# A change to a kernel

A Trainium2 kernel in raw Bass. Each change is traced through the code before it is run; then its result is given, and at the end why.

## The inputs

From the reference program:

~~~python
kernel_name = 'mk_recurrent_d1_jaxref_r8_281d79'
~~~

The reference program's inputs, by name, type and shape:

~~~text
L0_attn_x: float32 [16, 256, 128]
L0_attn_Wq: float32 [128, 128]
L0_attn_Aq: float32 [128, 8]
L0_attn_Bq: float32 [8, 128]
L0_attn_Wk: float32 [128, 128]
L0_attn_Ak: float32 [128, 8]
L0_attn_Bk: float32 [8, 128]
L0_attn_Wv: float32 [128, 128]
L0_attn_Av: float32 [128, 8]
L0_attn_Bv: float32 [8, 128]
L0_attn_Wp: float32 [128, 128]
L0_ffn_W1: float32 [8, 128, 512]
L0_ffn_b1: float32 [8, 512]
L0_ffn_W2: float32 [8, 512, 128]
L0_ffn_b2: float32 [8, 128]
L0_ffn_Wr: float32 [128, 8]
L0_ffn_br: float32 [8]
~~~

## The kernel

This version passes the check below. Parts that the changes do not touch are left out, as marked.

~~~python
from contextlib import ExitStack
import numpy as np
import concourse.bass as bass
import concourse.mybir as mybir
F32 = mybir.dt.float32
BF16 = mybir.dt.bfloat16
I32 = mybir.dt.int32
U32 = mybir.dt.uint32
ALU = mybir.AluOpType
ACT = mybir.ActivationFunctionType
AX = mybir.AxisListType
P = 128
NB, T, D = 16, 256, 128
NT = NB * T // P
H, DH = 16, 8
NP = H // 2
BLK = 64
NBLK = T // BLK
RANK = 8
LORA_SCALE = 16 / RANK
E, HID = 8, 512
VL = BLK
NC_H = HID // P
W2, NB1, CROW = HID, HID + NC_H * D, HID + NC_H * D + NC_H
WB = CROW + D
SLOT_TILES = (NB * T + E * (P - 1)) // P
SLOT_ROWS = (SLOT_TILES + 3) // 4 * 4
EPS = 1e-5
LN_GROUPS = (slice(0, 4), slice(4, 16), slice(16, NT))
NEG = -1e30
PLACES_BOTH = ((2,), (5,), ())
PLACES_Q = ((0, 1), (3,), (4,))
PLACES_K = ((3, 4), (0,), (1,))
COPIES = [len(both) + len(q) + len(k) for both, q, k in zip(PLACES_BOTH, PLACES_Q, PLACES_K)]
PART_BUFS = 4
ROW_STEP = 8
CONST_SLOT, MAX_SLOT = 6, 7
FIRST_MAX, MAX_STEP = ROW_STEP + MAX_SLOT, 2 * ROW_STEP
MAX_PARTS = 4
HALF = 64
STACKS = 4
XT = ((0, 1), (1, 2)) + tuple((b, b + 2) for b in range(2, NB, 2))
NX = len(XT)
XT_OF = {b: m for m, (b0, b1) in enumerate(XT) for b in range(b0, b1)}
NORM_VEC, NORM_ACT = (0, 1), (2, 4, 5)
NORM_POOL = tuple(n for n in range(NT) if n not in NORM_VEC + NORM_ACT)
UNITS = ([(3, (p, p + 1)) for p in range(0, NP, 2)] + [(2, (p, p + 1)) for p in range(0, NP, 2)]
         + [(1, tuple(range(p, p + 4))) for p in (0, 4)] + [(0, tuple(range(NP)))])
NU = len(UNITS)
GROUPS = ((0, 1), (2, 3), (4, 5), (6, 7), (8, 9), (10,))
NG = len(GROUPS)
BURSTS = ((0, 1, 2, 3), (4, 5, 6, 7), (8, 9, 10))
NPV = len(BURSTS)
BURST_OF = {u: n for n, units in enumerate(BURSTS) for u in units}
BURST_AT = {2: (0, 0), 4: (0, 1), 0: (1, 2)}
PROBS = 8
AHEAD = 4
TURN_O, PROJECT, TURN_MAX, TURN_BACK, VALUES_OF, OUT = 1, 1, 2, 3, 3, 4
ROWS_TURN = 3 * NG + 1
TILE_OFFSETS = (1, 2, 4, 5)
TURNS = [ROWS_TURN + t // 4 * NG + TILE_OFFSETS[t % 4] for t in range(SLOT_TILES + 1)]
PLACES = [divmod(g, NG) for g in TURNS]
TILES_AT = {place: (t,) for t, place in enumerate(PLACES)}
QUADS = (SLOT_TILES + 3) // 4
ROWS_PLACE = divmod(ROWS_TURN, NG)
TURN_AT = {PLACES[4 * q - 2]: q for q in range(1, QUADS)} | {ROWS_PLACE: 0}
FETCH_AT = {divmod(ROWS_TURN - 3 + n, NG): (2 * n, 2 * n + 1) for n in range(4)}
FETCH_AT |= {divmod(TURNS[t - 8] + (1 if TURNS[t - 8] % NG == 0 else 0), NG): (t,) for t in range(8, SLOT_TILES)}
EXPERT_AT = {(0, g): g for g in range(NG)} | {(1, 1): 6, (1, 2): 7}
KEEP_ROWS_AT = {(0, 1): 0, (0, 2): 1, (0, 4): 2, (1, 2): 3}
K_ON_ACT = 2
CROW_AT = (1, 4)
CROW_SPREAD_AT = (1, 5)
FIRST_WEIGHTS_AT = (2, 5)
XT_AT = {(0, g): (g + 3,) for g in range(2, 6)}
LOGITS_AT = {divmod(g + 1, NG): ms for (_, g), ms in XT_AT.items()}
CHOOSE_AT, COUNT_AT, RANK_AT, SLOTS_AT = (1, 0), (1, 1), (1, 2), (1, 3)
TILE_HOT_AT = (1, 4)
ROW_HOT_AT = {(1, 5): 0, (2, 0): 1, (2, 1): 2, (2, 2): 3}
IDS_AT, TILE_EXPERTS_AT = (2, 3), (2, 4)
PROJECT_FIRST = {6: 2, 8: 3}
TURN_FIRST = {(0, 4): 2, (0, 7): 3, (0, 9): 4}
LOGITS_FIRST = {(0, 3): 0, (0, 5): 1, (0, 7): 2, (0, 9): 3, (1, 0): 4}
MOMENTS_FIRST = {(0, u): 13 + u for u in range(3, NU)} | {(1, u): 24 + u for u in range(8)}
MAX_FIRST = (1, 2)
CHUNK = 4
CHUNKS = NT // CHUNK
FIRST_LOAD = TURNS[-1] + 2
LOAD_AT = {divmod(FIRST_LOAD + c, NG): c for c in range(CHUNKS)}
GATE_AT = {divmod(FIRST_LOAD + 2 + c, NG): c for c in range(CHUNKS)}
PRODUCT_AT = {divmod(i * NG + g + 1, NG): c for (i, g), c in GATE_AT.items()}
GATED_AT = {max(divmod(i * NG + g + 1, NG), (2 * c + 3, 0)): c for (i, g), c in PRODUCT_AT.items() if c < CHUNKS - 1}
POOL_ADDS = 4
STORE_AT = {divmod(i * NG + g + 2, NG): c for (i, g), c in GATED_AT.items()}
def bank_uses():
    vec, act = [], []
    for b in range(2):
        act.append(("xT", b))
        vec.append(("qk", b))
    act.append(("v", 0))
    for b in range(2):
        for u in range(NU):
            vec.append(("max", b, u))
            if b == 0 and u in PROJECT_FIRST:
                vec.append(("qk", PROJECT_FIRST[u]))
            if (b, u) in TURN_FIRST:
                act.append(("xT", TURN_FIRST[b, u]))
            if (b, u) in LOGITS_FIRST:
                vec.append(("logits", LOGITS_FIRST[b, u]))
            if (b, u) == MAX_FIRST:
                act.append(("nmax", 0))
    for i in range(NB):
        for g, units in enumerate(GROUPS):
            for u in units:
                act.append(("scores", i, u))
                if i + 2 < NB:
                    vec.append(("max", i + 2, u))
            act += [("xT", m) for m in XT_AT.get((i, g), ())]
            vec += [("logits", m) for m in LOGITS_AT.get((i, g), ())]
            if i > 0 and g == TURN_O:
                vec.append(("o_tok", i - 1))
            if i + AHEAD < NB and g == PROJECT:
                vec.append(("qk", i + AHEAD))
            if i + 1 < NB and g == TURN_MAX:
                act.append(("nmax", i + 1))
            if i > 0 and g == TURN_BACK:
                act.append(("o2T", i - 1))
            if i + 1 < NB and g == VALUES_OF:
                act.append(("v", i + 1))
            if i > 0 and g == OUT:
                act.append(("s", i - 1))
            if (i, g) == COUNT_AT:
                act.append(("counts",))
            if (i, g) == RANK_AT:
                vec.append(("rank",))
            if (i, g) == IDS_AT:
                vec.append(("ids",))
            if (i, g) == CROW_AT:
                vec.append(("crow",))
            if (i, g) == CROW_SPREAD_AT:
                vec += [("crow", 0), ("crow", 1)]
            if (i, g) in TURN_AT:
                act.append(("rows", TURN_AT[i, g]))
            for t in TILES_AT.get((i, g), ()):
                if t < SLOT_TILES:
                    vec.append(("hidden", t))
                if t > 0:
                    vec.append(("y", t - 1))
    vec.append(("o_tok", NB - 1))
    act += [("o2T", NB - 1), ("s", NB - 1)]
    return {key: (n % 4, n // 4) for n, key in enumerate(vec)}, {key: (n % 3, n // 3) for n, key in enumerate(act)}
VEC, ACTS = bank_uses()
def program(nc, x, w_dense, lora, br, b1, w_experts, const_f32, const_bf16, const_rows, zero_rows, out):
    x_tiles = x.rearrange("b (j p) d -> p (b j) d", p=P)
    out_tiles = out.rearrange("b (j p) d -> p (b j) d", p=P)
    xn_dram = nc.dram_tensor("normalised_rows", [NT * P, D], F32).ap()
    xn_tiles = xn_dram.rearrange("(n p) d -> p n d", p=P)
    y_dram = nc.dram_tensor("expert_rows", [(NT + SLOT_ROWS) * P, D], F32).ap()
    y_tiles = y_dram[0:NT * P].rearrange("(n p) d -> p n d", p=P)
    const_bf16, const_rows, zero_rows = (a.bitcast(BF16) for a in (const_bf16, const_rows, zero_rows))
    ctx = ExitStack()
    with ctx:
        def sb(name, shape, dt=F32):
            return ctx.enter_context(nc.sbuf_tensor(name, shape, dt))
        def sem(name):
            return ctx.enter_context(nc.semaphore(name))
        banks = [ctx.enter_context(nc.psum_tensor(f"bank{i}", [P, 512], F32)) for i in range(8)]
        vec_bank, act_bank, pv_bank = banks[0:4], banks[4:7], banks[7]
        cf = sb("cf", [P, 2 * P + 64 + NT + SLOT_ROWS + E])
        ident_f = cf[:, 0:P]
# ... lines 171 to 189 left out
        wp_sb = dense[:, 3 * P:4 * P]
# ... lines 191 to 203 left out
        x_all = sb("x_all", [P, NT, D])
# ... lines 205 to 233 left out
        oT = sb("oT", [P, 512])
        rz = sb("rz", [P, 2 * H])
        o_tok = sb("o_tok", [P, 2, D])
        o2T = sb("o2T", [P, 2 * P])
# ... lines 238 to 250 left out
        y_tok = xn_all
# ... lines 252 to 261 left out
        S = {n: sem(n) for n in names}
        vec_full, vec_empty = ([sem(f"vec_{n}{k}") for k in range(4)] for n in ("full", "empty"))
        act_full, act_empty = ([sem(f"act_{n}{k}") for k in range(3)] for n in ("full", "empty"))
        def wait(eng, name, value):
            if value > 0:
                eng.wait_ge(S[name], value)
        def lens(unit):
            n, pairs = UNITS[unit]
            return n, pairs, BLK * (n + 1)
        def wait_vec_full(eng, *key):
            k, use = VEC[key]
            eng.wait_ge(vec_full[k], use + 1)
            return vec_bank[k], vec_empty[k]
        def wait_act_full(eng, *key):
            k, use = ACTS[key]
            eng.wait_ge(act_full[k], use + 1)
            return act_bank[k], act_empty[k]
        def wait_vec_emptied(eng, *key):
            k, use = VEC[key]
            eng.wait_ge(vec_empty[k], use + 1)
        def wait_act_emptied(eng, *key):
            k, use = ACTS[key]
            eng.wait_ge(act_empty[k], use + 1)
        def store_q(eng, b, part):
            eng.wait_ge(S[f"part{part + 1}_done"], b + 1)
            for c in PLACES_Q[part]:
                eng.dma_start(q_all[c::ROW_STEP, b % STACKS], parts[:, b % PART_BUFS, part, 0]).then_inc(S[f"q{part + 1}_out{b % PART_BUFS}"], 16)
        def store_k(eng, b, part):
            eng.wait_ge(S[f"part{part + 1}_done"], b + 1)
            for c in PLACES_K[part]:
                eng.dma_start(k_all[c::ROW_STEP, b % STACKS], parts[:, b % PART_BUFS, part, 1]).then_inc(S[f"q{part + 1}_out{b % PART_BUFS}"], 16)
        def load_const_rows(eng, c, s0, s1):
            for j in range(2):
                eng.dma_start(qk_all[CONST_SLOT + j::ROW_STEP, s0:s1].rearrange("x b p s t -> x b (p s t)"),
                              const_rows[j].unsqueeze(1).to_broadcast([P // ROW_STEP, s1 - s0, 2 * NP * T])).then_inc(S[f"const_rows{c}"], 16)
        block = ctx.enter_context(nc.Block())
        @block.sync
        def _(sp):
            def load_x(c, n0, n1):
                sp.dma_start(x_all[:, n0:n1, :], x_tiles[:, n0:n1, :]).then_inc(S[f"x_in{c}"], 16)
            load_x(0, 0, 4)
            sp.dma_start(cf[:, 0:P], const_f32[:, 0:P]).then_inc(S["ident_in"], 16)
# ... lines 304 to 307 left out
            def clear_max_rows(b):
                wait_act_emptied(sp, "scores", b - STACKS, NU - 1)
                sp.dma_start(q_all[FIRST_MAX::MAX_STEP, b % STACKS], zero_rows.rearrange("x (p t) -> x p t", p=NP)).then_inc(S[f"max_zeroed{b % 2}"], 16)
            def store_both(b, part):
                sp.wait_ge(S[f"part{part + 1}_done"], b + 1)
                for c in PLACES_BOTH[part]:
                    sp.dma_start(qk_all[c::ROW_STEP, b % STACKS].rearrange("x p s t -> x p (s t)"),
                                 parts[:, b % PART_BUFS, part].rearrange("p s t -> p (s t)")).then_inc(S[f"q{part + 1}_out{b % PART_BUFS}"], 16)
            def load_max_rows(b):
                wait_act_emptied(sp, "nmax", b)
                sp.dma_start(q_all[FIRST_MAX::MAX_STEP, b % STACKS], nmaxT[b % 2][:, :]).then_inc(S[f"max_in{b % 2}"], 16)
            def keep_rows(c):
                if c == 0:
                    sp.wait_ge(S["xn_vec"], len(NORM_VEC))
                    sp.wait_ge(S["xn_act"], len(NORM_ACT))
                sp.wait_ge(S["xn_pool"], len([n for n in NORM_POOL if n < 8 * (c + 1)]))
                sp.dma_start(xn_tiles[:, 8 * c:8 * (c + 1), :], xn_all[:, 8 * c:8 * (c + 1), :]).then_inc(S["rows_kept"], 16)
# ... lines 325 to 337 left out
            def load_expert(e):
                sp.dma_start(w_all[:, e, 0:NB1], w_experts[e]).then_inc(S["experts_in"], 16)
            def load_y(c):
                if c == 0:
                    for r in range(3):
                        sp.wait_ge(S[f"y_out{r}"], 16 * (SLOT_TILES // 3))
                tiles = slice(CHUNK * c, CHUNK * (c + 1))
                sp.dma_start(y_tok[:, tiles, :], y_tiles[:, tiles, :]).then_inc(S[f"gathered{c}"], 16)
            def store_out(c):
                if c < POOL_ADDS:
                    sp.wait_ge(S["added"], c + 1)
                else:
                    sp.wait_ge(S["added_vec"], c + 1 - POOL_ADDS)
                tiles = slice(CHUNK * c, CHUNK * (c + 1))
                sp.dma_start(out_tiles[:, tiles, :], y_tok[:, tiles, :]).then_inc(S["stored"], 16)
            for i in range(NB):
                for g in range(NG):
# ... lines 355 to 365 left out
                        if i + 1 < NB:
                            load_max_rows(i + 1)
                    if i > 0 and g == TURN_MAX + 2 and i + 3 < NB:
                        store_q(sp, i + 3, 2)
                        store_k(sp, i + 3, 2)
                    if (i, g) in EXPERT_AT:
                        load_expert(EXPERT_AT[i, g])
                    if (i, g) in KEEP_ROWS_AT:
                        keep_rows(KEEP_ROWS_AT[i, g])
                    if (i, g) in LOAD_AT:
                        load_y(LOAD_AT[i, g])
                    if (i, g) in STORE_AT:
                        store_out(STORE_AT[i, g])
            for c in range(CHUNKS - 1):
                if c not in STORE_AT.values() or [at for at, n in STORE_AT.items() if n == c][0] >= (NB, 0):
                    store_out(c)
            sp.wait_ge(S["added_vec"], CHUNKS - POOL_ADDS)
            sp.dma_start(out_tiles[:, NT - 4:NT - 2, :], y_tok[:, NT - 4:NT - 2, :]).then_inc(S["stored"], 16)
            sp.wait_ge(S["last_done"], 1)
            sp.dma_start(out_tiles[:, NT - 2:NT, :], y_tok[:, NT - 2:NT, :]).then_inc(S["stored"], 16)
            sp.wait_ge(S["stored"], (CHUNKS + 1) * 16)
        @block.gpsimd
        def _(pool):
            pool.memset(eps[:, :], EPS)
            pool.memset(zeros[:, :], 0.0).then_inc(S["zero_src"], 1)
            for r in range(2):
                pool.memset(v_diag[r][:, :, :, :], 0.0).then_inc(S["vd_zero"], 1)
            pool.memset(b1_flat[:, E * NC_H * E:], 0.0).then_inc(S["b1_pad"], 1)
            for r in range(2):
                pool.memset(nmax[r][:, :, :, :], 0.0).then_inc(S["nmax_zero"], 1)
            def third_part(b):
                r = b % PART_BUFS
                wait(pool, f"q3_out{r}", 16 * COPIES[2] * (b // PART_BUFS))
                pool.wait_ge(S["part2_done"], b + 1)
                pool.tensor_tensor(parts[:, r, 2], rem[:, b % 2], parts[:, r, 1], ALU.subtract).then_inc(S["part3_done"], 1)
            def normalise(n):
                pool.tensor_scalar(xn_all[:, n, :], x_all[:, n, :], rstd[:, n:n + 1], nmr[:, n:n + 1], ALU.mult, ALU.add).then_inc(S["xn_pool"], 1)
            def fetch_rows(t):
                q = t // 4
# ... lines 405 to 411 left out
            def tile_numbers():
                pool.wait_ge(S["tile_place_done"], 1)
                pool.tensor_tensor(tile_hot[:, :, 1, :], tile_hot[:, :, 1, :], tile_ids.unsqueeze(2).to_broadcast([P, NT, SLOT_ROWS]),
                                   ALU.mult).then_inc(S["tile_hot_done"], 1)
            def scatter_y(t):
                wait_vec_emptied(pool, "y", t)
                if t == 0:
                    pool.wait_ge(S["tokens_done"], 1)
                pool.indirect_dma_start(y_dram[:, :], bass.IndirectOffsetOnAxis(token_of[:, t:t + 1], axis=0),
                                        y_slot[:, t % 3, :], None).then_inc(S[f"y_out{t % 3}"], 16)
            def add_x(c):
                pool.wait_ge(S["gated_done"], c + 1)
                tiles = slice(CHUNK * c, CHUNK * (c + 1))
                pool.tensor_tensor(y_tok[:, tiles, :], y_tok[:, tiles, :], x_all[:, tiles, :], ALU.add).then_inc(S["added"], 1)
            pool.wait_ge(S["nmr_done"], 1)
            normalise(3)
            pool.wait_ge(S["vd_zero"], 2)
            pool.wait_ge(S["constants_in"], 16)
            for r in range(2):
                pool.tensor_copy(v_halves[r][:, :, :, DH], of_half.unsqueeze(1).to_broadcast([P, NBLK * NP, 2])).then_inc(S["vd_one"], 1)
            third_part(0)
            third_part(1)
# ... lines 434 to 459 left out
        def _(act):
# ... lines 461 to 465 left out
            def deviation(group):
                g = LN_GROUPS[group]
                act.wait_ge(S["var_done"], group + 1)
                act.activation(ln[:, 4, g], ln[:, 3, g], ACT.Sqrt, bias=eps[:, :], scale=1.0 / D).then_inc(S["std_done"], 1)
            def normalise(n):
                act.wait_ge(S["nmr_done"], 1 if n < 4 else 2)
                act.activation(xn_all[:, n, :], x_all[:, n, :], ACT.Identity, bias=nmr[:, n:n + 1], scale=rstd[:, n:n + 1]).then_inc(S["xn_act"], 1)
            def keep_xT(m):
                b0, b1 = XT[m]
                bank, emptied = wait_act_full(act, "xT", m)
                act.activation(xnT_all[:, b0:b1, :].rearrange("p b t -> p (b t)"), bank[:, 0:(b1 - b0) * T], ACT.Copy).then_inc(emptied, 1)
            def first_part(b):
                r = b % PART_BUFS
                bank, _ = wait_vec_full(act, "qk", b)
                wait(act, f"q1_out{r}", 16 * COPIES[0] * (b // PART_BUFS))
                act.activation(parts[:, r, 0], bank[:, :].rearrange("p (s t) -> p s t", s=2), ACT.Copy).then_inc(S["part1_done"], 1)
            def second_part(b):
                r = b % PART_BUFS
                wait_vec_emptied(act, "qk", b)
                wait(act, f"q2_out{r}", 16 * COPIES[1] * (b // PART_BUFS))
                act.activation(parts[:, r, 1], rem[:, b % 2], ACT.Copy).then_inc(S["part2_done"], 1)
            def keep_v(b):
                wait(act, "pv_ps", (b - 1) * NPV)
                bank, emptied = wait_act_full(act, "v", b)
                for a in range(2):
# ... lines 491 to 495 left out
            def max_rows(b):
                r = b % 2
                wait(act, f"max_in{r}", 16 * (b // 2))
                bank, emptied = wait_act_full(act, "nmax", b)
                act.activation(nmaxT[r][:, :], bank[0:2 * MAX_PARTS * NP, 0:T], ACT.Copy).then_inc(emptied, 1)
            def counts():
                bank, emptied = wait_act_full(act, "counts")
                act.activation(tile_counts[:, :, :], bank[:, 0:2].unsqueeze(2).to_broadcast([P, 2, P]), ACT.Copy).then_inc(emptied, 1)
            act.dma_start(br_sb[:, :], br.partition_broadcast(P)).then_inc(S["br_in"], 16)
            deviation(0)
# ... lines 506 to 533 left out
            act.activation(ln[:, 7, 0:1], ln[:, 4, 0:1], ACT.Exp, scale=-1.0)
            def out_o2T(b):
                bank, emptied = wait_act_full(act, "o2T", b)
                if b > 0:
                    wait_act_full(act, "s", b - 1)
                act.activation(o2T[:, :], bank[:, 0:2 * P], ACT.Copy).then_inc(emptied, 1)
            def out_s(b):
                bank, emptied = wait_act_full(act, "s", b)
                act.activation(s_all[:, 2 * b:2 * b + 2, :], bank[:, 0:2 * D].rearrange("p (j d) -> p j d", d=D), ACT.Copy, scale=0.5).then_inc(emptied, 1)
            def gate_tanh(c):
                tiles = slice(CHUNK * c, CHUNK * (c + 1))
                act.wait_ge(S[f"gathered{c}"], 16)
                wait(act, "gate_done", c - 1)
                act.activation(gate_e[c % 2], y_tok[:, tiles, :], ACT.Tanh, scale=0.5).then_inc(S["tanh_done"], 1)
            def turn_rows(q):
                bank, emptied = wait_act_full(act, "rows", q)
                tiles = min(4, SLOT_TILES - 4 * q)
                act.activation(xsT_slot[:, q % 2, 0:tiles, :].rearrange("p j k -> p (j k)"), bank[:, 0:tiles * P], ACT.Copy).then_inc(emptied, 1)
            def copy_weights(t):
                e = act.value_load(tile_expert[0:1, t:t + 1], min_val=0, max_val=E - 1)
                if t >= 3:
                    wait_vec_emptied(act, "y", t - 3)
                act.activation(w_slot[t % 3], w_all[:, bass.ds(e, 1), :].rearrange("p o f -> p (o f)"), ACT.Copy).then_inc(S["w_done"], 1)
            def keep_crow():
                bank, emptied = wait_vec_full(act, "crow")
                act.activation(crow_sb[:, :], bank[:, 0:D], ACT.Copy).then_inc(emptied, 1)
            def spread_crow(h):
                bank, emptied = wait_vec_full(act, "crow", h)
                act.activation(w_all[:, 4 * h:4 * h + 4, CROW:WB], bank[:, :].rearrange("p (e d) -> p e d", d=D), ACT.Copy).then_inc(emptied, 1)
            def keep_o(b):
                act.wait_ge(S["pv_ps"], (b + 1) * NPV)
                if b > 0:
                    wait_vec_full(act, "o_tok", b - 1)
                act.activation(oT[:, :], pv_bank[:, :], ACT.Copy).then_inc(S["oT_done"], 1)
            for i in range(NB):
                for g, units in enumerate(GROUPS):
                    for u in units:
                        n, pairs, ln_u = lens(u)
                        w, m = ln_u * len(pairs), i * NU + u
                        if m >= PROBS:
                            act.wait_ge(S["pv_ps"], (m - PROBS) // NU * NPV + BURST_OF[(m - PROBS) % NU] + 1)
                        bank, emptied = wait_act_full(act, "scores", i, u)
                        act.activation(probs[:, m % PROBS, 0:w], bank[:, 0:w], ACT.Exp).then_inc(emptied, 1)
                    if i > 0 and g == 0:
                        keep_o(i - 1)
                    if i + AHEAD < NB:
                        if g == PROJECT:
                            first_part(i + AHEAD)
                        if g == PROJECT + 1:
                            second_part(i + AHEAD)
                    if i + 1 < NB and g == TURN_MAX:
                        max_rows(i + 1)
                    if i > 0 and g == TURN_BACK:
                        out_o2T(i - 1)
                    if i + 1 < NB and g == VALUES_OF:
                        keep_v(i + 1)
                    if i > 0 and g == OUT:
                        out_s(i - 1)
                    if (i, g) == FIRST_WEIGHTS_AT:
                        act.wait_ge(S["tile_expert_done"], 1)
                        act.wait_ge(S["b1_done"], 1)
                        act.wait_ge(S["experts_in"], 16 * E)
                        wait_vec_full(act, "ids")
                        copy_weights(0)
                    for m in XT_AT.get((i, g), ()):
                        keep_xT(m)
                    if (i, g) == COUNT_AT:
                        counts()
                    if (i, g) == CROW_AT:
                        keep_crow()
                    if (i, g) == CROW_SPREAD_AT:
                        spread_crow(0)
                        spread_crow(1)
                    if (i, g) in TURN_AT:
                        turn_rows(TURN_AT[i, g])
                    for t in TILES_AT.get((i, g), ()):
                        if t + 1 < SLOT_TILES:
                            copy_weights(t + 1)
                    if (i, g) in GATE_AT:
                        gate_tanh(GATE_AT[i, g])
            keep_o(NB - 1)
            out_o2T(NB - 1)
        @block.vector
        def _(dve):
            seq = [0]
            def then(ins):
                seq[0] += 1
                ins.then_inc(S["dve_seq"], 1)
                dve.wait_ge(S["dve_seq"], seq[0])
            def moments(c, n0, n1):
                dve.wait_ge(S[f"x_in{c}"], 16)
                for n in range(n0, n1):
                    last = dve.bn_stats(stats[:, n, :], x_all[:, n, :])
                return last
            def unit_max(b, u):
                n, pairs, ln_u = lens(u)
                bank, emptied = wait_vec_full(dve, "max", b, u)
                dve.tensor_reduce(row_max[b % 2][:, n, pairs[0]:pairs[-1] + 1],
                                  bank[:, 0:ln_u * len(pairs)].rearrange("p (c k) -> p c k", k=ln_u), AX.X, ALU.max).then_inc(emptied, 1)
            def between(group, k):
                if group == 1 and k in (1, 4, 7):
                    unit_max(0, k // 3)
                if group == 2 and k in (1, 4, 7):
                    unit_max(1, 8 + k // 3)
            def follow(ins, group, k):
                seq[0] += 1
                ins.then_inc(S["dve_seq"], 1)
                between(group, k)
                dve.wait_ge(S["dve_seq"], seq[0])
            def statistics(group):
# ... lines 644 to 648 left out
                follow(dve.tensor_tensor(ln[:, 1, g], ln[:, 1, g], ln[:, 1, g], ALU.mult), group, 0)
                dve.scalar_tensor_tensor(ln[:, 3, g], ln[:, 1, g], 0.25 * D, ln[:, 2, g], ALU.mult, ALU.add).then_inc(S["var_done"], 1)
                between(group, 1)
                dve.wait_ge(S["var_done"], group + 1)
# ... lines 653 to 658 left out
                follow(dve.tensor_tensor(rstd[:, g], ln[:, 5, g], ln[:, 6, g], ALU.mult), group, 7)
                dve.scalar_tensor_tensor(nmr[:, g], ln[:, 0, g], -0.5, rstd[:, g], ALU.mult, ALU.mult).then_inc(S["nmr_done"], 1)
                dve.wait_ge(S["nmr_done"], group + 1)
            def normalise(n):
                dve.tensor_scalar(xn_all[:, n, :], x_all[:, n, :], rstd[:, n:n + 1], nmr[:, n:n + 1], ALU.mult, ALU.add).then_inc(S["xn_vec"], 1)
            def remainder(b):
                r = b % 2
                bank, emptied = wait_vec_full(dve, "qk", b)
                dve.wait_ge(S["part1_done"], b + 1)
                wait(dve, "part3_done", b - 1)
                dve.tensor_tensor(rem[:, r], bank[:, :].rearrange("p (s t) -> p s t", s=2), parts[:, b % PART_BUFS, 0], ALU.subtract).then_inc(emptied, 1)
# ... lines 670 to 679 left out
            then(last)
            dve.tensor_scalar(w_eff[:, 0, :], w_eff[:, 0, :], float(DH) ** -0.5, None, ALU.mult).then_inc(S["w_eff_done"], 1)
            moments(1, 4, 8)
            remainder(0)
# ... lines 684 to 687 left out
            def max_parts(b, n):
                r = b % 2
                if n == 0:
# ... lines 691 to 694 left out
                    dve.wait_ge(S["nmax_zero"], 2)
                    dve.tensor_scalar(nmax[r][:, :, 0, :], row_max[r][:, :, :], -1.0, None, ALU.mult).then_inc(S["nmax1"], 1)
                if n == 1:
                    dve.wait_ge(S["nmax1"], b + 1)
                    dve.scalar_tensor_tensor(nmax_rem[:, :, :], row_max[r][:, :, :], -1.0, nmax[r][:, :, 0, :],
                                             ALU.mult, ALU.subtract).then_inc(S["nmax_r"], 1)
                if n == 2:
                    dve.wait_ge(S["nmax_r"], b + 1)
# ... lines 703 to 709 left out
            def keep_logits(m):
# ... lines 711 to 716 left out
                dve.tensor_tensor(logits[:, tiles, :], bank[:, 0:2 * (b1 - b0) * E].rearrange("p (n e) -> p n e", e=E),
                                  br_sb[:, :].unsqueeze(1).to_broadcast([P, 2 * (b1 - b0), E]), ALU.add).then_inc(emptied, 1)
            def choose():
                for m in range(NX):
# ... lines 721 to 724 left out
                then(dve.tensor_reduce(r32[:, 1, :], m3[0], AX.X, ALU.min))
                dve.tensor_tensor(onehot_b[:, :, :], iota3, r32[:, 1, :].unsqueeze(2).to_broadcast(shape), ALU.is_equal).then_inc(S["onehot_done"], 1)
            def maxima_between(i, g, k):
                if k < len(GROUPS[g]):
                    unit_max(i + 2, GROUPS[g][k])
            def chained(ins, at, k):
                seq[0] += 1
                ins.then_inc(S["dve_seq"], 1)
                maxima_between(*at, k)
                dve.wait_ge(S["dve_seq"], seq[0])
# ... lines 735 to 743 left out
            def token_slots():
                bank, emptied = wait_vec_full(dve, "rank")
                dve.tensor_tensor(m3[1], bank[:, 0:NT * E].rearrange("p (n e) -> p n e", e=E),
                                  r8[:, 4, :].unsqueeze(1).to_broadcast(shape), ALU.add).then_inc(emptied, 1)
                wait_vec_emptied(dve, "rank")
                then(dve.tensor_tensor(m3[2], m3[1], onehot_b[:, :, :], ALU.mult))
# ... lines 750 to 752 left out
                then(dve.tensor_copy(r32[:, 4, :], r32i[:, 1, :]))
                dve.scalar_tensor_tensor(r32[:, 5, :], r32[:, 4, :], -float(P), r32[:, 3, :], ALU.mult, ALU.add).then_inc(S["slots_done"], 1)
                dve.wait_ge(S["slots_done"], 1)
            def tile_onehot():
                hot = [P, NT, SLOT_ROWS]
                then(dve.tensor_tensor(tile_hot[:, :, 1, :], iota_slot.unsqueeze(1).to_broadcast(hot),
                                       r32[:, 4, :].unsqueeze(2).to_broadcast(hot), ALU.is_equal))
                dve.tensor_scalar(tile_hot[:, :, 0, :], tile_hot[:, :, 1, :], place1, None, ALU.mult).then_inc(S["tile_place_done"], 1)
            def row_onehot(c):
                for n in range(8 * c, 8 * (c + 1)):
                    last = dve.tensor_scalar(row_hot[:, n, :], iota_row, r32[:, 5, n:n + 1], None, ALU.is_equal)
                last.then_inc(S["row_hot_done"], 1)
            def keep_ids():
                bank, emptied = wait_vec_full(dve, "ids")
                then(dve.tensor_copy(r40[:, 0, :], bank[:, 0:SLOT_ROWS]))
                dve.scalar_tensor_tensor(r40[:, 1, :], bank[:, SLOT_ROWS:2 * SLOT_ROWS], float(P), r40[:, 0, :], ALU.mult, ALU.add).then_inc(emptied, 1)
                wait_vec_emptied(dve, "ids")
                dve.tensor_scalar(from_row[:, :], r40[:, 1, :], -1.0, 0.0, ALU.add, ALU.max).then_inc(S["rows_done"], 1)
                then(dve.scalar_tensor_tensor(r40[:, 0, :], r40[:, 1, :], 0.0, spare_ids, ALU.is_equal, ALU.mult))
                dve.scalar_tensor_tensor(token_of[:, :], r40[:, 1, :], -1.0, r40[:, 0, :], ALU.add, ALU.add).then_inc(S["tokens_done"], 1)
            def tile_experts():
                te_shape = [1, SLOT_TILES, E]
                chained(dve.tensor_tensor(te_cmp[:, :, :], iota_tile.unsqueeze(2).to_broadcast(te_shape),
                                          r8[0:1, 2, :].unsqueeze(1).to_broadcast(te_shape), ALU.is_ge), TILE_EXPERTS_AT, 0)
                chained(dve.tensor_reduce(te_f[:, 0, :], te_cmp[:, :, :], AX.X, ALU.add), TILE_EXPERTS_AT, 1)
                then(dve.tensor_scalar(te_f[:, 1, :], te_f[:, 0, :], float(E - 1), None, ALU.min))
                dve.tensor_copy(tile_expert[:, :], te_f[:, 1, :]).then_inc(S["tile_expert_done"], 1)
            def bias_columns():
                dve.wait_ge(S["b1_in"], 16)
                dve.tensor_scalar(w_all[:, :, NB1:CROW], b1_sb[:, :, :], -1.0, None, ALU.mult).then_inc(S["b1_done"], 1)
                then(dve.tensor_scalar(b1_cols, b1_sb[:, :, :].unsqueeze(3).to_broadcast([P, E, NC_H, E]), 0.0, None, ALU.max))
                flat = b1_flat[:, 0:E * NC_H * E]
                for c in range(NC_H):
                    dve.tensor_copy(flat[:, c * E::NC_H * E + 1][:, 0:E], b1_sb[:, :, c]).then_inc(S["b1_cols_done"], 1)
            for b in range(2):
# ... lines 788 to 799 left out
                if b == 0:
                    for n in range(4):
                        max_parts(0, n)
            def divide(b, second):
                k, use = VEC["o_tok", b]
                ov = vec_bank[k][:, :].rearrange("p (c k) -> p c k", k=16)
                if not second:
                    dve.wait_ge(vec_full[k], use + 1)
                    dve.reciprocal(rz[:, :], ov[:, :, DH]).then_inc(S["rz_done"], 1)
                else:
                    dve.wait_ge(S["rz_done"], b + 1)
                    if b > 0:
                        wait_act_full(dve, "o2T", b - 1)
                    dve.tensor_tensor(o_tok[:, :, :].rearrange("p j (c d) -> p (j c) d", d=DH), ov[:, :, 0:DH],
                                      rz[:, :].unsqueeze(2).to_broadcast([P, 2 * H, DH]), ALU.mult).then_inc(vec_empty[k], 1)
            def relu(t):
                k, use = VEC["hidden", t]
                dve.wait_ge(vec_full[k], use + 1)
                dve.wait_ge(S["w_done"], t + 1)
                dve.tensor_tensor(hT[:, t % 2], vec_bank[k][:, :].rearrange("p (c k) -> p c k", c=NC_H),
                                  w_slot[t % 3][:, NB1:CROW].unsqueeze(2).to_broadcast([P, NC_H, P]), ALU.max).then_inc(vec_empty[k], 1)
            def keep_y(t):
                bank, emptied = wait_vec_full(dve, "y", t)
                wait(dve, f"y_out{t % 3}", 16 * (t // 3))
                dve.tensor_tensor(y_slot[:, t % 3, :], bank[:, 0:D], w_slot[t % 3][:, CROW:WB], ALU.add).then_inc(emptied, 1)
            def gate_product(c):
                tiles = slice(CHUNK * c, CHUNK * (c + 1))
                dve.wait_ge(S["tanh_done"], c + 1)
                dve.scalar_tensor_tensor(y_tok[:, tiles, :], gate_e[c % 2], 1.0, y_tok[:, tiles, :], ALU.add, ALU.mult).then_inc(S["gate_done"], 1)
            def gated(c, tiles):
                wait_act_emptied(dve, "s", (tiles.stop - 1) // 2)
                dve.wait_ge(S["gate_done"], c + 1)
                dve.tensor_tensor(y_tok[:, tiles, :], y_tok[:, tiles, :], s_all[:, tiles, :], ALU.mult).then_inc(S["gated_done"], 1)
            def add_x(c, tiles):
                dve.wait_ge(S["gated_done"], c + 1)
                dve.tensor_tensor(y_tok[:, tiles, :], y_tok[:, tiles, :], x_all[:, tiles, :], ALU.add).then_inc(S["added_vec"], 1)
            for i in range(NB):
                for g, units in enumerate(GROUPS):
# ... lines 838 to 862 left out
                    if (i, g) == IDS_AT:
                        keep_ids()
                    if (i, g) == TILE_EXPERTS_AT:
                        tile_experts()
                    if g == PROJECT and i + AHEAD < NB:
                        remainder(i + AHEAD)
                    for t in TILES_AT.get((i, g), ()):
                        if t < SLOT_TILES:
                            relu(t)
                        if t > 0:
                            keep_y(t - 1)
                    if (i, g) in PRODUCT_AT:
                        gate_product(PRODUCT_AT[i, g])
                    if (i, g) in GATED_AT:
                        c = GATED_AT[i, g]
                        gated(c, slice(CHUNK * c, CHUNK * (c + 1)))
                        if c >= POOL_ADDS:
                            add_x(c, slice(CHUNK * c, CHUNK * (c + 1)))
            divide(NB - 1, False)
            divide(NB - 1, True)
            gated(CHUNKS - 1, slice(NT - 4, NT - 2))
            add_x(CHUNKS - 1, slice(NT - 4, NT - 2))
            tiles = slice(NT - 2, NT)
            bank, _ = wait_act_full(dve, "s", NB - 1)
            then(dve.scalar_tensor_tensor(y_tok[:, tiles, :], bank[:, 0:2 * D].rearrange("p (j d) -> p j d", d=D), 0.5,
                                          y_tok[:, tiles, :], ALU.mult, ALU.mult))
            dve.tensor_tensor(y_tok[:, tiles, :], y_tok[:, tiles, :], x_all[:, tiles, :], ALU.add).then_inc(S["last_done"], 1)
        @block.tensor
        def _(pe):
            def begin_vec(*key):
                k, use = VEC[key]
                if use > 0:
                    pe.wait_ge(vec_empty[k], use)
                return vec_bank[k], vec_full[k]
            def begin_act(*key):
                k, use = ACTS[key]
                if use > 0:
                    pe.wait_ge(act_empty[k], use)
                return act_bank[k], act_full[k]
            pe.wait_ge(S["zero_src"], 1)
            cold = zeros[:, :].bitcast(BF16)
            def warm(count, bank):
                for n in range(count):
                    pe.matmul(bank[:, :], cold[:, 0:P], cold.unsqueeze(1).to_broadcast([P, 2, 2 * D]), start=True, stop=True)
            warm(8, vec_bank[3])
            pe.wait_ge(S["dense_in"], 32)
# ... lines 909 to 912 left out
            def normalised(n):
                for sem_name, tiles in (("xn_vec", NORM_VEC), ("xn_act", NORM_ACT), ("xn_pool", NORM_POOL)):
                    if n in tiles:
                        pe.wait_ge(S[sem_name], tiles.index(n) + 1)
            def turn(m):
                b0, b1 = XT[m]
                bank, full = begin_act("xT", m)
                for j in range(2 * (b1 - b0)):
                    normalised(2 * b0 + j)
                    last = pe.transpose(bank[:, j * P:(j + 1) * P], xn_all[:, 2 * b0 + j, :], ident_f)
                last.then_inc(full, 1)
            def project(b):
                bank, full = begin_vec("qk", b)
                wait_act_emptied(pe, "xT", XT_OF[b])
                for n in range(2):
                    last = pe.matmul(bank[:, n * T:(n + 1) * T], w_eff[:, n, :], xnT_all[:, b, :], start=(n == 0), stop=True, skip_group_check=True)
                last.then_inc(full, 1)
            def project_v(b):
                bank, full = begin_act("v", b)
                for n in range(NBLK):
                    for a in range(2):
                        last = pe.matmul(bank[HALF * a:HALF * a + HALF, n * BLK:(n + 1) * BLK], xnT_all[:, b, n * BLK:(n + 1) * BLK],
                                         w_v[:, a, :], start=(n == 0), stop=True, skip_group_check=True)
                last.then_inc(full, 1)
# ... lines 937 to 944 left out
            def count_tiles():
                pe.wait_ge(S["onehot_done"], 1)
                bank, full = begin_act("counts")
                oh = onehot_b[:, :, :].rearrange("p n e -> p (n e)")
                for h in range(2):
                    last = pe.matmul(bank[:, h:h + 1], oh[:, h * P:(h + 1) * P], one_b, start=(h == 0), stop=True, skip_group_check=True)
                last.then_inc(full, 1)
# ... lines 952 to 1030 left out
            def values(b, burst):
                if burst == 0:
                    pe.wait_ge(S["v_half_done"], b + 1)
                    wait_act_emptied(pe, "v", b)
                    wait(pe, "oT_done", b)
                for w in BURSTS[burst]:
                    n, pairs, ln_u = lens(w)
                    kb = NBLK - 1 - n
                    wait_act_emptied(pe, "scores", b, w)
                    for c, p in enumerate(pairs):
                        j, half = p % 4, p // 4
                        last = pe.matmul(pv_bank[32 * j:32 * j + 32, half * T + kb * BLK:(half + 1) * T], v_diag[b % 2][:, kb, p, :],
                                         probs[:, (b * NU + w) % PROBS, c * ln_u:(c + 1) * ln_u], start=(kb == 0 and half == 0), stop=(kb == NBLK - 1),
                                         skip_group_check=True)
                last.then_inc(S["pv_ps"], 1)
            def turn_max(b):
                pe.wait_ge(S["nmax3"], b + 1)
# ... lines 1048 to 1052 left out
                last.then_inc(full, 1)
            def turn_o(b):
                pe.wait_ge(S["oT_done"], b + 1)
                bank, full = begin_vec("o_tok", b)
                for j in range(2):
                    for g in range(2):
                        last = pe.transpose(bank[:, (j * 2 + g) * P:(j * 2 + g + 1) * P], oT[:, g * T + j * P:g * T + (j + 1) * P], ident_f)
                last.then_inc(full, 1)
            def turn_o_back(b):
                wait_vec_emptied(pe, "o_tok", b)
                bank, full = begin_act("o2T", b)
                for j in range(2):
                    last = pe.transpose(bank[:, j * P:(j + 1) * P], o_tok[:, j, :], ident_f)
                last.then_inc(full, 1)
            def out_project(b):
                wait_act_emptied(pe, "o2T", b)
                bank, full = begin_act("s", b)
                for j in range(2):
                    last = pe.matmul(bank[:, j * P:(j + 1) * P], o2T[:, j * P:(j + 1) * P], wp_sb[:, :],
                                     start=(j == 0), stop=True, skip_group_check=True)
                last.then_inc(full, 1)
            def turn_rows(q):
                bank, full = begin_act("rows", q)
                for j in range(min(4, SLOT_TILES - 4 * q)):
                    pe.wait_ge(S[f"xs_in{(4 * q + j) % 8}"], 16 * (q // 2 + 1))
                    last = pe.transpose(bank[:, j * P:(j + 1) * P], xs_slot[:, q % 2, j, 0:D], ident_f)
                last.then_inc(full, 1)
            def hidden(t):
                pe.wait_ge(S["w_done"], t + 1)
                wait_act_emptied(pe, "rows", t // 4)
                bank, full = begin_vec("hidden", t)
                for c in range(NC_H):
                    last = pe.matmul(bank[:, c * P:(c + 1) * P], w_slot[t % 3][:, c * P:(c + 1) * P], xsT_slot[:, t // 4 % 2, t % 4, :],
                                     start=(c == 0), stop=True, skip_group_check=True)
                last.then_inc(full, 1)
            def output(t):
                wait_vec_emptied(pe, "hidden", t)
                bank, full = begin_vec("y", t)
                for c in range(NC_H):
                    last = pe.matmul(bank[:, 0:D], hT[:, t % 2, c, :], w_slot[t % 3][:, W2 + c * D:W2 + (c + 1) * D],
                                     start=(c == 0), stop=(c == NC_H - 1))
                last.then_inc(full, 1)
            def constant_rows():
# ... lines 1096 to 1099 left out
                for e in range(E):
                    for c in range(NC_H):
                        chunk = NC_H * e + c
                        pe.matmul(bank[32 * c:32 * c + 32, 0:D], b1_flat[:, E * chunk:E * chunk + 32], w_all[:, e, W2 + c * D:W2 + (c + 1) * D],
                                  start=(e == 0), stop=(e == E - 1 and c > 0), skip_group_check=True)
                pe.matmul(bank[0:32, 0:D], ones_f[0:E, 0:32], b2_sb, start=False, stop=True, skip_group_check=True).then_inc(full, 1)
            def spread_rows(h):
                wait_vec_emptied(pe, "crow")
# ... lines 1108 to 1135 left out
            for i in range(NB):
                for g, units in enumerate(GROUPS):
# ... lines 1138 to 1157 left out
                    if i > 0 and g == OUT:
                        out_project(i - 1)
                    if (i, g) == COUNT_AT:
                        count_tiles()
                    if (i, g) == RANK_AT:
                        rank()
                    if (i, g) == IDS_AT:
                        slot_tokens()
                    if (i, g) == CROW_AT:
                        constant_rows()
                    if (i, g) == CROW_SPREAD_AT:
                        spread_rows(0)
                        spread_rows(1)
                    if (i, g) in TURN_AT:
                        turn_rows(TURN_AT[i, g])
                    for t in TILES_AT.get((i, g), ()):
                        if t < SLOT_TILES:
                            hidden(t)
                        if t > 0:
                            output(t - 1)
            values(NB - 1, NPV - 1)
            turn_o(NB - 1)
            turn_o_back(NB - 1)
            out_project(NB - 1)
def shape_constants():
    def bf16_bits(a):
        u = np.asarray(a, np.float32).view(np.uint32)
        return ((u + 0x7fff + ((u >> 16) & 1)) >> 16).astype(np.uint16)
    def value(bits):
        return (bits.astype(np.uint32) << 16).view(np.float32)
    f = np.zeros((P, 2 * P + 64 + NT + SLOT_ROWS + E), np.float32)
    f[:, 0:P] = np.eye(P)
    f[:, P:2 * P] = 1.0
    f[:, 2 * P:2 * P + E] = np.arange(E) - E
    f[:, 2 * P + 8:2 * P + 8 + SLOT_ROWS] = np.arange(SLOT_ROWS)
    f[:, 2 * P + 52] = np.arange(P) + 1
    f[0:BLK, 2 * P + 50] = 1
    f[BLK:, 2 * P + 51] = 1
    f[:, 2 * P + 64:2 * P + 64 + NT] = np.arange(NT)
    f[:, 2 * P + 64 + NT:2 * P + 64 + NT + SLOT_ROWS] = NT * P + 1 + np.arange(P * SLOT_ROWS).reshape(P, SLOT_ROWS)
    f[:, 2 * P + 64 + NT + SLOT_ROWS:] = np.arange(P)[:, None] % 32 == np.arange(E)
    i, j = np.arange(P)[:, None] % BLK, np.arange(BLK)[None, :]
    n, m = np.arange(P)[:, None], np.arange(P)[None, :]
    rows, columns = np.arange(NT * E)[:, None], np.arange((NT + 1) * E)[None, :]
    later = (rows % E == columns % E) & (rows // E < columns // E)
    later = later.reshape(2, P, (NT + 1) * E).transpose(1, 0, 2).reshape(P, 2 * (NT + 1) * E)
    b = np.concatenate([np.where(j > i, NEG, 0), np.where(j < i, NEG, 0), n == m, n < m, later, np.ones((P, 2)), 0 * n + m], axis=1)
    start = 2.0 ** (-2.0 ** (-(np.log2(H) - 3)))
    slope = np.array([start * start ** h for h in range(H)], np.float32).astype(np.float64)
    rise = slope.reshape(NP, 2).T[:, :, None] * np.arange(T)
    rise = rise.reshape(2, NP * T)
    cut, rest = [], rise
    for _ in range(3):
        cut.append(value(bf16_bits(rest)))
        rest = rest - cut[-1].astype(np.float64)
    q, k = np.zeros((2, 2, DH, NP * T)), np.zeros((2, 2, DH, NP * T))
    for c in range(3):
        q[0, :, c], k[0, :, c] = 1, -cut[c]
        q[0, :, 3 + c], k[0, :, 3 + c] = cut[c], 1
        k[1, :, 1 + 2 * c] = 1
    rows = np.stack([a.reshape(2, 2 * DH, NP, T) for a in (q, k)], axis=3).reshape(2, 2 * DH, 2 * NP * T)
    return f, bf16_bits(b), bf16_bits(rows)
def kernel(L0_attn_x, L0_attn_Wq, L0_attn_Aq, L0_attn_Bq, L0_attn_Wk, L0_attn_Ak, L0_attn_Bk, L0_attn_Wv, L0_attn_Av,
# ... lines 1221 to 1223 left out
    def pair_order(w):
        w = np.asarray(w)
        return w.reshape(w.shape[0], NP, 2, DH).transpose(0, 2, 3, 1).reshape(w.shape[0], H * DH)
    def halves(w):
        w = np.asarray(w)
        return w.reshape(w.shape[0], NP, 2, DH).transpose(0, 2, 1, 3).reshape(w.shape[0], H * DH)
# ... lines 1230 to 1244 left out
    args = [nc.dram_tensor(n, a.shape, mybir.dt.from_np(a.dtype), kind="ExternalInput").ap() for n, a in arrays.items()]
    out = nc.dram_tensor("out", (NB, T, D), F32, kind="ExternalOutput").ap()
# ... lines 1247 to 1250 left out
~~~

## The check

Each version is built for the chip and then run in the instruction-level simulator with its race detector on. The run must end, and the outputs must be finite and agree with the reference within bounds. A version can fail by a data race, a semaphore race, a deadlock, NaN or inf, wrong values, a read of memory that it has not written, or a refusal by the build. The simulator fills memory that was never written with NaN and refuses most reads of bytes that still belong to an earlier tile. The race detector takes semaphore waits and drains, with what follows from them, as order. Queue order serves between TensorE's matmuls and transposes, except in the row-tile case below; on another engine it does not order a compute instruction's write after an earlier compute instruction's read, whatever the distance. It also counts as data races, when nothing orders them, two engines on one PSUM bank and 32-partition quadrant, reads included; two matmuls from different row tiles of one tiling mode into one bank and quadrant; and two Pool instructions in which different Q7 cores both read or both write the same 16 partitions, the cores being counted from each operand's start partition. A wait on an engine's compute instruction covers its earlier compute instructions. Most reads of SBUF or PSUM bytes last written under another tensor's name are refused, padding included.

## Change 1, to the kernel above

~~~diff
--- before.py
+++ after.py
@@ -146,8 +146,9 @@
                     vec.append(("hidden", t))
                 if t > 0:
                     vec.append(("y", t - 1))
-    vec.append(("o_tok", NB - 1))
-    act += [("o2T", NB - 1), ("s", NB - 1)]
+    for j in range(2):
+        vec.append(("o_tok", NB - 1, j))
+        act += [("o2T", NB - 1, j), ("s", NB - 1, j)]
     return {key: (n % 4, n // 4) for n, key in enumerate(vec)}, {key: (n % 3, n // 3) for n, key in enumerate(act)}
 VEC, ACTS = bank_uses()
 def program(nc, x, w_dense, lora, br, b1, w_experts, const_f32, const_bf16, const_rows, zero_rows, out):
@@ -381,9 +382,10 @@
                     store_out(c)
             sp.wait_ge(S["added_vec"], CHUNKS - POOL_ADDS)
             sp.dma_start(out_tiles[:, NT - 4:NT - 2, :], y_tok[:, NT - 4:NT - 2, :]).then_inc(S["stored"], 16)
-            sp.wait_ge(S["last_done"], 1)
-            sp.dma_start(out_tiles[:, NT - 2:NT, :], y_tok[:, NT - 2:NT, :]).then_inc(S["stored"], 16)
-            sp.wait_ge(S["stored"], (CHUNKS + 1) * 16)
+            for j in range(2):
+                sp.wait_ge(S["last_done"], j + 1)
+                sp.dma_start(out_tiles[:, NT - 2 + j, :], y_tok[:, NT - 2 + j, :]).then_inc(S["stored"], 16)
+            sp.wait_ge(S["stored"], (CHUNKS + 2) * 16)
         @block.gpsimd
         def _(pool):
             pool.memset(eps[:, :], EPS)
@@ -560,6 +562,17 @@
             def spread_crow(h):
                 bank, emptied = wait_vec_full(act, "crow", h)
                 act.activation(w_all[:, 4 * h:4 * h + 4, CROW:WB], bank[:, :].rearrange("p (e d) -> p e d", d=D), ACT.Copy).then_inc(emptied, 1)
+            def last_o(j):
+                act.wait_ge(S["pv_ps"], (NB - 1) * NPV + NPV - 1 + j)
+                if j == 0:
+                    wait_vec_full(act, "o_tok", NB - 2)
+                act.activation(oT[:, :].rearrange("p (g t) -> p g t", g=2)[:, :, j * P:(j + 1) * P],
+                               pv_bank[:, :].rearrange("p (g t) -> p g t", g=2)[:, :, j * P:(j + 1) * P], ACT.Copy).then_inc(S["oT_done"], 1)
+            def last_o2T(j):
+                bank, emptied = wait_act_full(act, "o2T", NB - 1, j)
+                if j == 0:
+                    wait_act_full(act, "s", NB - 2)
+                act.activation(o2T[:, j * P:(j + 1) * P], bank[:, 0:P], ACT.Copy).then_inc(emptied, 1)
             def keep_o(b):
                 act.wait_ge(S["pv_ps"], (b + 1) * NPV)
                 if b > 0:
@@ -576,6 +589,8 @@
                         act.activation(probs[:, m % PROBS, 0:w], bank[:, 0:w], ACT.Exp).then_inc(emptied, 1)
                     if i > 0 and g == 0:
                         keep_o(i - 1)
+                    if (i, g) == (NB - 1, 5):
+                        last_o(0)
                     if i + AHEAD < NB:
                         if g == PROJECT:
                             first_part(i + AHEAD)
@@ -611,8 +626,9 @@
                             copy_weights(t + 1)
                     if (i, g) in GATE_AT:
                         gate_tanh(GATE_AT[i, g])
-            keep_o(NB - 1)
-            out_o2T(NB - 1)
+            last_o2T(0)
+            last_o(1)
+            last_o2T(1)
         @block.vector
         def _(dve):
             seq = [0]
@@ -878,15 +894,21 @@
                         gated(c, slice(CHUNK * c, CHUNK * (c + 1)))
                         if c >= POOL_ADDS:
                             add_x(c, slice(CHUNK * c, CHUNK * (c + 1)))
-            divide(NB - 1, False)
-            divide(NB - 1, True)
-            gated(CHUNKS - 1, slice(NT - 4, NT - 2))
-            add_x(CHUNKS - 1, slice(NT - 4, NT - 2))
-            tiles = slice(NT - 2, NT)
-            bank, _ = wait_act_full(dve, "s", NB - 1)
-            then(dve.scalar_tensor_tensor(y_tok[:, tiles, :], bank[:, 0:2 * D].rearrange("p (j d) -> p j d", d=D), 0.5,
-                                          y_tok[:, tiles, :], ALU.mult, ALU.mult))
-            dve.tensor_tensor(y_tok[:, tiles, :], y_tok[:, tiles, :], x_all[:, tiles, :], ALU.add).then_inc(S["last_done"], 1)
+            for j in range(2):
+                bank, emptied = wait_vec_full(dve, "o_tok", NB - 1, j)
+                ov = bank[:, 0:2 * P].rearrange("p (c k) -> p c k", k=16)
+                dve.reciprocal(rz[:, j * H:(j + 1) * H], ov[:, :, DH]).then_inc(S["rz_done"], 1)
+                dve.wait_ge(S["rz_done"], NB + j)
+                dve.tensor_tensor(o_tok[:, j, :].rearrange("p (c d) -> p c d", d=DH), ov[:, :, 0:DH],
+                                  rz[:, j * H:(j + 1) * H].unsqueeze(2).to_broadcast([P, H, DH]), ALU.mult).then_inc(emptied, 1)
+                if j == 0:
+                    gated(CHUNKS - 1, slice(NT - 4, NT - 2))
+                    add_x(CHUNKS - 1, slice(NT - 4, NT - 2))
+            for j in range(2):
+                n = NT - 2 + j
+                bank, _ = wait_act_full(dve, "s", NB - 1, j)
+                then(dve.scalar_tensor_tensor(y_tok[:, n, :], bank[:, 0:D], 0.5, y_tok[:, n, :], ALU.mult, ALU.mult))
+                dve.tensor_tensor(y_tok[:, n, :], y_tok[:, n, :], x_all[:, n, :], ALU.add).then_inc(S["last_done"], 1)
         @block.tensor
         def _(pe):
             def begin_vec(*key):
@@ -1071,6 +1093,20 @@
                     last = pe.matmul(bank[:, j * P:(j + 1) * P], o2T[:, j * P:(j + 1) * P], wp_sb[:, :],
                                      start=(j == 0), stop=True, skip_group_check=True)
                 last.then_inc(full, 1)
+            def last_turn(j):
+                pe.wait_ge(S["oT_done"], NB + j)
+                bank, full = begin_vec("o_tok", NB - 1, j)
+                for g in range(2):
+                    last = pe.transpose(bank[:, g * P:(g + 1) * P], oT[:, g * T + j * P:g * T + (j + 1) * P], ident_f)
+                last.then_inc(full, 1)
+            def last_back(j):
+                wait_vec_emptied(pe, "o_tok", NB - 1, j)
+                bank, full = begin_act("o2T", NB - 1, j)
+                pe.transpose(bank[:, 0:P], o_tok[:, j, :], ident_f).then_inc(full, 1)
+            def last_out(j):
+                wait_act_emptied(pe, "o2T", NB - 1, j)
+                bank, full = begin_act("s", NB - 1, j)
+                pe.matmul(bank[:, 0:P], o2T[:, j * P:(j + 1) * P], wp_sb[:, :], start=True, stop=True, skip_group_check=True).then_inc(full, 1)
             def turn_rows(q):
                 bank, full = begin_act("rows", q)
                 for j in range(min(4, SLOT_TILES - 4 * q)):
@@ -1175,10 +1211,13 @@
                             hidden(t)
                         if t > 0:
                             output(t - 1)
+            last_turn(0)
             values(NB - 1, NPV - 1)
-            turn_o(NB - 1)
-            turn_o_back(NB - 1)
-            out_project(NB - 1)
+            last_turn(1)
+            last_back(0)
+            last_out(0)
+            last_back(1)
+            last_out(1)
 def shape_constants():
     def bf16_bits(a):
         u = np.asarray(a, np.float32).view(np.uint32)
~~~

### Trace

1. The hunks, in order.
- `bank_uses`: replaces `("o_tok", 15)` by two keys with j, and `("o2T", 15)`, `("s", 15)` by o2T0, s0, o2T1, s1. This touches bank and use numbers of `vec_bank` and `act_bank`.
- Sync tail: two stores of out tiles 30 and 31 on `last_done` 1 and 2; the final wait on `stored` is (8+2)*16.
- ACT definitions: `last_o(j)` copies half the columns of `pv_bank` to `oT` and increments `oT_done`; `last_o2T(j)` copies 128 columns to `o2T`.
- ACT loop: `last_o(0)` at (15, 5).
- ACT tail: `last_o2T(0)`, `last_o(1)`, `last_o2T(1)`.
- DVE tail: the division per j into `rz`, `o_tok`; gated/add of tiles 28:30 after j = 0; then the final product and add per j.
- PE definitions: `last_turn`, `last_back`, `last_out`.
- PE tail: `last_turn(0)`, `values(15, 2)`, `last_turn(1)`, `last_back(0)`, `last_out(0)`, `last_back(1)`, `last_out(1)`.

2. Bank numbering. The last act entries are scores(15,8), scores(15,9), s(14), scores(15,10), o2T0, s0, o2T1, s1. With three banks, o2T0 reuses the bank of scores(15,9), s0 that of s(14), o2T1 that of scores(15,10), s1 that of o2T0. Each earlier occupant has an `emptied` increment on ACT. The unreleased s0 has no successor on its bank. The vec list ends max(15,9), max(15,10), o_tok(13), o_tok(14), o_tok(15,0), o_tok(15,1); `SLOT_TILES` is 5112//128 = 39 and the last tile turn is 78, place (13, 0), so no tile use comes in i = 15. The two new entries reuse the banks of max(15,9) and max(15,10), both released by `unit_max`. The PE issue order of the new keys equals the list order. Numbering closes.

3. Does `last_o(0)` read finished sums? It waits `(NB - 1) * NPV + NPV - 1 + j` = 47: three bursts for each of 15 batches, plus bursts 0 and 1 of batch 15. Units 0-3 have n = 3, so kb = 0; units 4-7 have kb = 1; units 8, 9 have kb = 2; unit 10 has kb = 3. `values` writes `half * T + kb * BLK` to the end of the half, so burst 2 writes only columns 128..255 of each half. Columns 0..127, which `[:, :, 0:P]` names, are complete at 47. The Trainium skill's PSUM page permits a synchronised read of a partial sum inside a group.

4. Can burst 2 on PE meet that ACT read in the one bank? PE issues `last_turn(0)` first, with `pe.wait_ge(S["oT_done"], NB + j)`, a wait for 16. `keep_o(0)` to `keep_o(14)` run at i = 1..15, 15 increments; `last_o(0)` is the 16th. So the read has ended before `values(15, 2)` starts. For j = 1 the count is 48, after burst 2. No collision.

5. `oT` overwrite. `turn_o(14)` reads all of `oT`; `last_o(0)` has `wait_vec_full(act, "o_tok", NB - 2)`, whose increment is on the last of those transposes. `last_o(1)` comes later on ACT and inherits that wait. It writes columns 128..255 of each half while `last_turn(0)` reads 0..127. Disjoint.

6. Progress of the loop to (15, 5). ACT exps scores(15,10), then waits `pv_ps` >= 47. `BURST_AT = {2: (0, 0), 4: (0, 1), 0: (1, 2)}` places batch 15's burst 0 at g = 2 and burst 1 at g = 4 and batch 14's burst 2 at (15, 0); the placing line on PE is left out, but the names and the tail call of burst 2 fit this. Burst 1 needs scores 4-7 emptied, which ACT did in groups 2 and 3. ACT passes, `oT_done` becomes 16, and PE runs `last_turn(0)` and `values(15, 2)`, whose scores 8, 9, 10 are emptied. `pv_ps` reaches 48.

7. DVE tail, j = 0. `wait_vec_full(dve, "o_tok", NB - 1, 0)` is met by `last_turn(0)`. The old explicit wait on o2T(14) is gone: can `o_tok` be overwritten under `turn_o_back(14)`? That ran earlier on PE than `last_turn(0)`, and the Trainium skill's TensorE page says matmuls complete in program order, so the full wait covers it. The write of `rz` after `divide(14, True)` read it: `turn_o_back(14)` waited for that divide through `wait_vec_emptied`, so the same PE wait orders it. `rz_done` stands at 15 after the loop, 16 at j = 0 and 17 at j = 1, equal to NB + j. Shapes: 256 columns give 16 chunks of 16; `o_tok[:, j, :]` gives 16 by 8. Both agree.

8. The ACT tail against the PE tail. After the loop ACT does `last_o2T(0)` first, whose opening line is `bank, emptied = wait_act_full(act, "o2T", NB - 1, j)`. Who raises that? Only `last_back(0)`, with `pe.transpose(bank[:, 0:P], o_tok[:, j, :], ident_f).then_inc(full, 1)`. On PE, `last_back(0)` stands behind `last_turn(1)`, whose first line waits `oT_done` >= NB + 1 = 17.

9. Who supplies the 17th `oT_done`? Count: 15 from `keep_o`, 1 from `last_o(0)` at (15, 5), and the next is `last_o(1)`. In the ACT tail `last_o(1)` is written after `last_o2T(0)`. Thus PE at `last_turn(1)` needs `last_o(1)`, ACT cannot reach `last_o(1)` until o2T(15,0) is full, and PE cannot fill it until it passes `last_turn(1)`.

10. Could the full wait on o2T(15,0) be met by another increment? Its threshold is use + 1 on that bank. The preceding use is scores(15,9), and the next is s1, issued by PE later still. Each use gives one increment, so the count stays one short. Could TensorE issue `last_back(0)` early? The TensorE page allows only LDWEIGHTS to be pulled ahead; the sequencer's wait for 17 stands in front in any case. The cycle holds on every schedule.

11. Remaining places. DVE completes j = 0, gated and add, then waits for o_tok(15,1), which never fills. `last_done` stays 0, so sync stops at its first wait for it. Its count would have been sound: `then` on the second product covers the first add, and ten stores match (8+2)*16 (seven chunks, one pair, two single tiles). `o2T` halves would have been guarded by the wait on s(14). The final products read s0 and s1 in different banks, each after its full.

12. Weighing. No data race, bad count or illegal operand is visible before the tail. The cycle of steps 8 to 10 between PE (`oT_done` >= 17) and ACT (o2T(15,0) full) is certain and timing does not matter. The forecast is a deadlock at the end of batch 15.

Verdict before the run: it deadlocks (chance of passing: 2 in 100).

### Result

The version deadlocked.

~~~text
DeadlockException: Deadlock detected!
simulate(): machine quiescent with 11 timeline(s) still parked — deadlock:
  Core 0: ACT waits for PE, PE waits for ACT.
  Core 0: ACT is stuck at I-2499 (EventSemaphore, just before kernel.py:575): act_full0 (Sem204) is 86 and must be >= 87. PE I-9307 (Matmult, kernel.py:1105) would add 1, but comes 4 instructions after I-9302, where PE is stuck; 1 more instruction would add to it.
  Core 0: PE is stuck at I-9302 (EventSemaphore, just before kernel.py:1100): oT_done (Sem164) is 16 and must be >= 17. ACT I-2502 (Activation, kernel.py:569) would add 1, but comes 2 instructions after I-2499, where ACT is stuck.
  Core 0: PL is stuck at I-9331 (EventSemaphore, just after kernel.py:427): barrier_Pool_Activation_PE_DVE_SP_gather (Sem96) is 0 and must be >= 4. ACT I-9322 (Drain, just after kernel.py:575) would add 1, but comes 5 instructions after I-2499, where ACT is stuck; 3 more instructions would add to it.
  Core 0: DVE is stuck at I-3855 (Reciprocal, kernel.py:900): vec
~~~

## Trying a fix

Steps 8 to 10 found it: ACT waits for `act_full0` (86, needs 87), which `last_back(0)` raises; PE waits before `last_turn(1)` for `oT_done` (16, needs 17), which `last_o(1)` raises. Issuing `last_o(1)` first on ACT breaks the cycle and keeps PE's interleaved order.

~~~diff
--- before.py
+++ after.py
@@ -627,6 +627,6 @@
                     if (i, g) in GATE_AT:
                         gate_tanh(GATE_AT[i, g])
+            last_o(1)
             last_o2T(0)
-            last_o(1)
             last_o2T(1)
         @block.vector
~~~

`last_o(1)` needs only `pv_ps` 48 from `values(NB - 1, NPV - 1)`, which PE issues before `last_turn(1)`. Each later wait then has an earlier supplier: DVE empties `o_tok`, PE fills o2T, ACT empties it. `oT` halves stay disjoint, and the wait on `s` of batch 14 still precedes both `o2T` writes. Counts do not move. The remaining risk is a hidden race in the tail that the deadlock kept from running, which the recount does not show. Chance of passing: 93 in 100.

The patched version passed the check.

The pass confirms that the swap on ACT cures the deadlock and that no race shows in the tail, in the simulator only; the patched version was not run on a chip. Both splits stay and no wait is added. Given up is the chance to copy half 0 of `o2T` before half 1 of `oT`. By the code, moving `last_back(0)` ahead of `last_turn(1)` on PE would also break the cycle; no run tested that.

## Why change 1 failed

The rule that decides comes from the code and the message: a wait blocks all later instructions of its engine, so two in-order engines that each wait for an increment standing later on the other never proceed, whatever the timing, where no other instruction that can still run raises either count far enough. In the unsplit kernel `keep_o`, `turn_o`, `turn_o_back`, `out_o2T` stood in one dependency order on the two engines. A chip would hang too: unsatisfiable semaphore waits are a usual cause of kernel hangs.

The trace in hindsight. The cause was reached correctly, and steps 8 to 10 decided it.

The recount gives 47 and 48 for `pv_ps`, 15 + 1 for `oT_done`, place (13, 0) for turn 78 and ten stores.

Step 6 rested on left-out PE lines for the placing of bursts; the failing run confirms that ACT got past `last_o(0)`. DVE stuck at a Reciprocal fits step 11. No run showed a second fault. The pass of the patched version also supports the bank numbering and the overlaps closed in steps 2 to 7, in the simulator.

To carry over. When a stage chain between two in-order engines is split into halves, write both engines' new issue orders side by side and check that no wait for half 0 stands before the producer of half 1 on one engine while the other engine needs half 1 before it produces half 0.
